# A change to a kernel

A Trainium2 kernel in raw Bass. Each change is traced through the code before it is run; then its result is given, and at the end why.

## The inputs

From the reference program:

~~~python
kernel_name = 'mk_gnn_ffn_d1_gnn_r32_e8da1f'
~~~

The reference program's inputs, by name, type and shape:

~~~text
x: float32 [3125, 256]
src: int32 [53125]
dst: int32 [53125]
L0_gnn_eps: float32 [1]
L0_gnn_W1: float32 [256, 512]
L0_gnn_b1: float32 [512]
L0_gnn_W2: float32 [512, 256]
L0_gnn_b2: float32 [256]
L0_gnn_gamma: float32 [256]
L0_gnn_beta: float32 [256]
L0_ffn_Wg: float32 [256, 8]
L0_ffn_bg: float32 [8]
L0_ffn_W1: float32 [8, 256, 1024]
L0_ffn_b1: float32 [8, 1024]
L0_ffn_W2: float32 [8, 1024, 256]
L0_ffn_b2: float32 [8, 256]
~~~

## The kernel

This version passes the check below. Parts that the changes do not touch are left out, as marked.

~~~python
import concourse.bass as bass
from concourse import mybir
from contextlib import ExitStack
def gnn_moe_block(nc, x, src, dst, eps, g_w1, g_b1, g_w2, g_b2, gamma, beta,
                  wg, bg, e_w1, e_b1, e_w2, e_b2, out):
    fp32 = mybir.dt.float32
    i32 = mybir.dt.int32
    ALU = mybir.AluOpType
    ACT = mybir.ActivationFunctionType
    AX = mybir.AxisListType
    N, D = x.shape
    E = src.shape[0]
    NE, _, H = e_w1.shape
    GH = g_w1.shape[1]
    P = 128
    K = D // P
    GM = GH // P
    EM = H // P
    T = -(-N // P)
    NP = T * P
    LAST = N - (T - 1) * P
    CH = 4
    GE = CH * P
    G = -(-E // GE)
    GFULL = E // GE
    GREST = E - GFULL * GE
    W = 64
    SLOTS = 8
    BANKS = 4
    assert G % SLOTS == 0 and G <= P and GREST > 0
    FAR = 8192.0
    PIECE = 5
    NPIECE = T // PIECE
    MC = 256
    MG = -(-N // MC)
    AC = MG * MC
    MLAST = N - (MG - 1) * MC
    IT = G // SLOTS
    assert NP + W <= AC
    RT = 256
    RH = RT // P
    CAP = (-(-N // RT) + 1) * RT
    ROW = D + 4
    META = D
    BIG = 1.0e6
    BN_EPS = 1e-5
    WOPS = 7
    xn_dram = nc.dram_tensor("xn_dram", [NP, D], fp32, kind="Internal").ap()
    slots_dram = nc.dram_tensor("slots_dram", [NE * CAP, ROW], fp32, kind="Internal").ap()
    y_dram = nc.dram_tensor("y_dram", [2 * NP, D], fp32, kind="Internal").ap()
    ctx = ExitStack()
    with ctx:
        def sb(name, shape, dt=fp32):
            return ctx.enter_context(nc.sbuf_tensor(name, shape, dt))
        def sem(name):
            return ctx.enter_context(nc.semaphore(name))
        x_sb = sb("x_sb", [P, T, D])
        xn = sb("xn", [P, T, ROW])
        agg = sb("agg", [P, K, AC])
        ident = sb("ident", [P, P])
        ones = sb("ones", [P, P])
        upper = sb("upper", [P, P])
# ... lines 63 to 85 left out
        ahead = sb("ahead", [P, G])
        tab_mlp = sb("tab_mlp", [P, IT + 2], i32)
# ... lines 88 to 95 left out
        gw1 = xn_flat[:, 0:K * GH].rearrange("p (k h) -> p k h", h=GH)
        gw2 = xn_flat[:, K * GH:K * GH + GM * D].rearrange("p (m d) -> p m d", d=D)
        hid = xn_flat[:, K * GH + GM * D:K * GH + GM * D + GM * MC].rearrange("p (m c) -> p m c", c=MC)
# ... lines 99 to 102 left out
        NB = NE * EM + GM + 3 * K
# ... lines 104 to 107 left out
        bgb = sb("bgb", [P, NE])
# ... lines 109 to 111 left out
        lg = sb("lg", [P, T, NE])
        lg2 = sb("lg2", [P, T, NE])
        eqs = sb("eqs", [P, T, NE])
        m1 = sb("m1", [P, T, NE])
        m2 = sb("m2", [P, T, NE])
        msum = sb("msum", [P, T, NE])
        tot = sb("tot", [P, T, NE])
        incl = sb("incl", [P, T, NE])
        posn = sb("posn", [P, T, NE])
        v1 = sb("v1", [P, T])
        v2 = sb("v2", [P, T])
        r1 = sb("r1", [P, T])
        r2 = sb("r2", [P, T])
        ex = sb("ex", [P, T])
        w1v = sb("w1v", [P, T])
        w2v = sb("w2v", [P, T])
        valid = sb("valid", [P, T])
        novalid = sb("novalid", [P, T])
        posf = sb("posf", [P, 2, T])
        posi = sb("posi", [P, 2, T], i32)
        rank_e = sb("rank_e", [P, NE])
        eoff = sb("eoff", [P, NE])
        tok = sb("tok", [P, T])
# ... lines 135 to 137 left out
        tab_tile = sb("tab_tile", [P, NE + 1], i32)
# ... lines 139 to 154 left out
        ps = [ctx.enter_context(nc.psum_tensor(f"ps{b}", [P, 512], fp32)) for b in range(8)]
# ... lines 156 to 159 left out
        pads_set, x_pad_set, consts, pool_seq, dve_seq, act_seq = (
            sem(n) for n in ("pads_set", "x_pad_set", "consts", "pool_seq", "dve_seq", "act_seq"))
        dst_ready, src_ready, lists_T, table_ready, bias_T, bias_ready = (
            sem(n) for n in ("dst_ready", "src_ready", "lists_T", "table_ready", "bias_T", "bias_ready"))
        mv_ready, rstd_ready, xn_ready, xn_T, agg_set = (
            sem(n) for n in ("mv_ready", "rstd_ready", "xn_ready", "xn_T", "agg_set"))
        slot_free, idx_ready, near_ready, onehot_ready, win_mm, win_done = (
            sem(n) for n in ("slot_free", "idx_ready", "near_ready", "onehot_ready", "win_mm", "win_done"))
        rows_in = [sem(f"rows_in{s}") for s in range(SLOTS)]
        mm1_done, relu_done, mm2_done, h_done, bn_ready, bn_var, bn_rstd = (
            sem(n) for n in ("mm1_done", "relu_done", "mm2_done", "h_done", "bn_ready", "bn_var", "bn_rstd"))
        bn_applied, h_T, res_done, mv2_ready, rstd2_ready, xn2_ready, xn2_T, xT_ready, gate_done = (
            sem(n) for n in ("bn_applied", "h_T", "res_done", "mv2_ready", "rstd2_ready", "xn2_ready", "xn2_T",
                             "xT_ready", "gate_done"))
        diff_ready, exp_ready, mask_ready, rank_mm, route_ready, slots_in, pads_in = (
            sem(n) for n in ("diff_ready", "exp_ready", "mask_ready", "rank_mm", "route_ready", "slots_in", "pads_in"))
        xs_in, xs_T, xsT_ready, meta_ready, e_mm1, gelu_done, e_mm2, expert_done, wsel_ready, y_ready, ybuf_free = (
            sem(n) for n in ("xs_in", "xs_T", "xsT_ready", "meta_ready", "e_mm1", "gelu_done", "e_mm2",
                             "expert_done", "wsel_ready", "y_ready", "ybuf_free"))
        pe_waited = sem("pe_waited")
        pool_waited, shift_ready = sem("pool_waited"), sem("shift_ready")
        y_out, y_seq, bn_chunks = sem("y_out"), sem("y_seq"), sem("bn_chunks")
        y_in = [sem(f"y_in{q}") for q in range(NPIECE)]
        out_ready, out_stored = sem("out_ready"), sem("out_stored")
        block = ctx.enter_context(nc.Block())
        def rows_of(t0, t1):
            return slice(t0 * P, t1 * P)
        def piece_io(eng, sems, load, t0, t1, dram, tile):
            full = min(t1, T - 1)
            a, b = tile[:, t0:full, 0:D], dram[rows_of(t0, full), :].rearrange("(t p) d -> p t d", p=P)
            eng.dma_start(*((a, b) if load else (b, a))).then_inc(sems, 16)
            if t1 == T:
                a, b = tile[0:LAST, T - 1, 0:D], dram[(T - 1) * P:N, :]
                eng.dma_start(*((a, b) if load else (b, a))).then_inc(sems, 16)
        def table(eng, tab, i, lo, hi):
            return eng.value_load(tab[0:1, bass.ds(i, 1)], min_val=lo, max_val=hi)
        MAXSTEP = G * (NP // W + 1) + 1
        MAXTILE = NE * (-(-N // RT)) + 1
        def window(first, step, first_step, most):
            return nc.s_assert_within(first + (step - first_step) * W, 0, most,
                                      skip_runtime_bounds_check_because="a window starts at or before the last node")
        def extra_steps(eng, s0, s1, body):
            with eng.If(s1 > s0 + 1):
                with eng.Fori(s0 + 1, s1) as s:
                    body(s)
            eng.nop()
        def y_pair(t0, t1):
            second = agg[:, :, :].rearrange("p k n -> p (k n)")[:, 0:T * D].rearrange("p (t d) -> p t d", d=D)
            return xn[:, t0:t1, 0:D], second[:, t0:t1, :]
        def copy_xT(act, t):
            act.wait_ge(xn2_T, t + 1)
            if t >= 2:
                act.wait_ge(gate_done, t - 1)
            act.activation(xT[t % 2][:, :, :], ps[4 + t % 2][:, 0:K * P].rearrange("p (k c) -> p k c", c=P), ACT.Copy)\
               .then_inc(xT_ready, 1)
        def complete_columns(eng, i, body):
            n0 = table(eng, tab_mlp, IT + 1 - i, 0, MG)
            n1 = table(eng, tab_mlp, IT - i, 0, MG)
            with eng.If(n1 > n0):
                with eng.Fori(n0, n1) as n:
                    body(n)
            eng.nop()
        def remaining_columns(eng, body):
            n0 = table(eng, tab_mlp, 1, 0, MG)
            with eng.If(n0 < MG - 1):
                with eng.Fori(n0, MG - 1) as n:
                    body(n)
            eng.nop()
# ... lines 228 to 291 left out
        def _(pool):
# ... lines 293 to 317 left out
            pool.iota(tok[:, :], pattern=[[P, T]], base=0, channel_multiplier=1,
                      allow_small_or_imprecise_dtypes=True).then_inc(consts, 1)
            pool.memset(padrow[:, :, :], 0.0).then_inc(consts, 1)
            pool.wait_ge(consts, 11)
            pool.memset(padrow[:, :, META + 3:META + 4], BIG).then_inc(consts, 1)
            def row_scales(t0, t1, ready, count, done):
                pool.wait_ge(ready, count)
                pool.tensor_scalar(veps[:, t0:t1], mv[:, t0:t1, 1], BN_EPS, None, ALU.add).then_inc(pool_seq, 1)
                pool.tensor_scalar(nmean[:, t0:t1], mv[:, t0:t1, 0], -1.0, None, ALU.mult).then_inc(pool_seq, 1)
                pool.wait_ge(pool_seq, seq[0] + 2)
                pool.tensor_tensor(rstd[:, t0:t1], veps[:, t0:t1], halves[:, t0:t1], ALU.pow).then_inc(pool_seq, 1)
                seq[0] += 3
                pool.wait_ge(pool_seq, seq[0])
                pool.tensor_tensor(nbias[:, t0:t1], nmean[:, t0:t1], rstd[:, t0:t1], ALU.mult).then_inc(done, 1)
            seq = [5]
            for q in range(NPIECE):
                row_scales(q * PIECE, (q + 1) * PIECE, mv_ready, (q + 1) * PIECE, rstd_ready)
            pool.wait_ge(xn_stored, 16 * NPIECE)
            with pool.Fori(0, G // SLOTS) as i:
                for s in range(SLOTS):
                    pool.wait_ge(idx_ready, i * SLOTS + s + 1)
                    pool.sem_inc(pool_waited, 1)
                    for c in range(CH):
                        pool.indirect_dma_start(out=rows[s][:, c, :], out_offset=None, in_=xn_dram[:, :],
                                                in_offset=bass.IndirectOffsetOnAxis(ap=idx[s][:, c:c + 1], axis=0))\
                            .then_inc(rows_in[s], 16)
            pool.wait_ge(bn_var, K)
            pool.tensor_scalar(bnsh[:, :], bnmv[:, :, 1], BN_EPS, None, ALU.add).then_inc(pool_seq, 1)
            seq[0] += 1
            pool.wait_ge(pool_seq, seq[0])
            pool.tensor_tensor(bnsc[:, :], bnsh[:, :], halves[:, 0:K], ALU.pow).then_inc(bn_rstd, 1)
            for q in range(NPIECE):
                row_scales(q * PIECE, (q + 1) * PIECE, mv2_ready, (q + 1) * PIECE, rstd2_ready)
            pool.wait_ge(route_ready, 1)
            for t in range(T):
                for k in range(2):
                    pool.indirect_dma_start(out=slots_dram[:, :], in_=xn[:, t, :], in_offset=None,
                                            out_offset=bass.IndirectOffsetOnAxis(ap=posi[:, k, t:t + 1], axis=0),
                                            bounds_check=NE * CAP - 1, oob_is_err=False).then_inc(slots_in, 16)
            pool.sem_inc(ybuf_free, 1)
            for e in range(NE):
                j0 = table(pool, tab_tile, e, 1, MAXTILE)
                j1 = table(pool, tab_tile, e + 1, 1, MAXTILE)
                with pool.Fori(j0, j1) as j:
                    pool.wait_ge(y_ready, j)
                    pool.sem_inc(pool_waited, 1)
                    for a in range(RH):
                        pool.indirect_dma_start(out=y_dram[:, :], in_=ysb[:, a, :], in_offset=None,
                                                out_offset=bass.IndirectOffsetOnAxis(ap=desti[:, a:a + 1], axis=0),
                                                bounds_check=2 * NP - 1, oob_is_err=False).then_inc(y_out, 16)
                    pool.wait_ge(y_out, j * (16 * RH))
                    pool.sem_inc(ybuf_free, 1)
        @block.scalar
        def _(act):
            for b in range(2):
                act.dma_start(w1s[b][:, :, :], e_w1[b].rearrange("(k p) h -> p k h", p=P)).then_inc(l_w[b], 16)
                act.dma_start(w2s[b][:, :, :], e_w2[b].rearrange("(m p) d -> p m d", p=P)).then_inc(l_w[b], 16)
            act.dma_start(epsb[:, :], eps.rearrange("(a e) -> a e", a=1).broadcast_to((P, 1))).then_inc(l_small, 16)
            def normalise(t, ready, done):
                act.activation(xn[:, t, 0:D], x_sb[:, t, :], ACT.Identity,
                               bias=nbias[:, t:t + 1], scale=rstd[:, t:t + 1]).then_inc(done, 1)
# ... lines 379 to 384 left out
            with act.Fori(0, G // SLOTS) as i:
                for s in range(SLOTS):
                    g = i * SLOTS + s
                    s0 = table(act, tab_step, g, 1, MAXSTEP)
                    s1 = table(act, tab_step, g + 1, 1, MAXSTEP)
                    act.wait_ge(slot_free, g + 1)
                    act.activation(idx[s][:, :], srcT[:, bass.ds(g * CH, CH)], ACT.Copy).then_inc(idx_ready, 1)
                    def one_hot(step, shifts):
                        for c in range(CH):
                            act.activation(onehot[s][:, c, :], iota_w[:, :], ACT.Abs, bias=shifts(c)).then_inc(near_ready, 1)
                        act.wait_ge(near_ready, step * CH)
                        act.activation(onehot[s][:, :, :], onehot[s][:, :, :], ACT.Relu, scale=-1.0, bias=1.0)\
                           .then_inc(onehot_ready, 1)
                    def extra(step):
                        act.wait_ge(win_done, step)
                        k = nc.s_assert_within(step - s0, 0, NP // W - 1,
                                               skip_runtime_bounds_check_because="a span has at most NP / W windows")
                        act.activation(near_k[:, :], below[:, bass.ds(g * CH, CH)], ACT.Identity,
                                       bias=win_off[:, bass.ds(k, 1)]).then_inc(shift_ready, 1)
                        act.wait_ge(shift_ready, step)
                        one_hot(step, lambda c: near_k[:, c:c + 1])
# ... lines 406 to 411 left out
                    cols = slice(q * PIECE * P, (q + 1) * PIECE * P)
                    act.activation(agg[:, k, cols], agg[:, k, cols], ACT.Identity,
                                   bias=bnsh[:, k:k + 1], scale=bnsc[:, k:k + 1]).then_inc(bn_applied, 1)
            for q in range(NPIECE):
                act.wait_ge(rstd2_ready, q + 1)
                if q == 0:
                    act.wait_ge(xn_T, T)
                for t in range(q * PIECE, (q + 1) * PIECE):
                    normalise(t, rstd2_ready, xn2_ready)
                    if t >= 2:
                        copy_xT(act, t - 2)
            for t in range(T - 2, T):
                copy_xT(act, t)
            act.wait_ge(diff_ready, 1)
            act.activation(ex[:, :], v2[:, :], ACT.Exp).then_inc(exp_ready, 1)
            act.wait_ge(route_ready, 1)
            act.sem_inc(gelu_done, EM)
            for e in range(NE):
# ... lines 430 to 443 left out
        def _(dve):
            chain = [0]
            def link(ins):
                chain[0] += 1
                ins.then_inc(dve_seq, 1)
                dve.wait_ge(dve_seq, chain[0])
            dve.memset(x_sb[:, T - 1, :], 0.0).then_inc(x_pad_set, 1)
            dve.memset(agg[:, :, NP:AC], 0.0).then_inc(agg_set, 1)
            dve.wait_ge(l_edges, 64)
            dve.wait_ge(consts, 1)
            dve.tensor_copy(src_f[:, :], src_i[:, :]).then_inc(src_ready, 1)
            link(dve.tensor_copy(dst_f[:, :], dst_i[:, :]))
            dve.tensor_reduce(dminmax[:, 0:1], dst_f[:, :], AX.X, ALU.min).then_inc(dst_ready, 1)
            link(dve.scalar_tensor_tensor(out=dst_real[:, :], in0=dst_f[:, :], scalar=float(NP), in1=dst_f[:, :],
                                          op0=ALU.is_lt, op1=ALU.mult))
# ... lines 459 to 462 left out
            def row_stats(q, done):
                for t in range(q * PIECE, (q + 1) * PIECE):
                    ins = dve.bn_stats(stats[:, t, :], x_sb[:, t, :])
                link(ins)
                for t in range(q * PIECE, (q + 1) * PIECE):
                    dve.bn_aggr(mv[:, t, :], stats[:, t, :]).then_inc(done, 1)
            def set_agg(t):
                dve.wait_ge(xn_T, t + 1)
                dve.tensor_scalar(agg[:, :, t * P:(t + 1) * P],
                                  ps[4 + t % 4][:, 0:K * P].rearrange("p (k c) -> p k c", c=P),
                                  self_w[:, 0:1], None, ALU.mult).then_inc(agg_set, 1)
            dve.wait_ge(l_small, 16 * 8)
            self_w = epsb
            link(dve.tensor_scalar_add(epsb[:, :], epsb[:, :], 1.0))
            for q in range(NPIECE):
                dve.wait_ge(l_x[q], 32 if q == NPIECE - 1 else 16)
                row_stats(q, mv_ready)
            dve.wait_ge(lists_T, 3)
# ... lines 481 to 495 left out
            link(dve.tensor_copy(tab_step[:, 1:G + 1], rem[:, :]))
            link(dve.tensor_copy(tab_win[:, :], wmin[:, :]))
            link(dve.tensor_tensor_scan(ahead[:, :], ones[:, 0:G], ps[2][:, 256:256 + G], float(NP), ALU.mult, ALU.min))
            link(dve.tensor_copy(tab_mlp[:, 1:IT + 1], ahead[:, :].rearrange("p (i s) -> p i s", s=SLOTS)[:, :, SLOTS - 1]))
            link(dve.tensor_scalar(tab_mlp[:, 1:IT + 1], tab_mlp[:, 1:IT + 1], MC.bit_length() - 1, None,
                                   ALU.arith_shift_right))
            link(dve.memset(tab_mlp[:, 0:1], MG))
# ... lines 503 to 512 left out
            dve.sem_inc(relu_done, GM)
            dve.sem_inc(h_done, K)
            def mlp_out(n, real):
                for m in range(GM):
                    if m % 2 == 0:
                        dve.wait_ge(mm1_done, n * (GM // 2) + m // 2 + 1)
                    dve.tensor_scalar(hid[:, m, :], ps[4 + m // 2][:, m % 2 * MC:(m % 2 + 1) * MC],
                                      bcol[:, B_G1 + m:B_G1 + m + 1], 0.0, ALU.add, ALU.max).then_inc(relu_done, 1)
                dve.wait_ge(mm2_done, n + 1)
                for k in range(K):
                    dve.tensor_scalar(agg[:, k, bass.ds(n * MC, MC)], ps[6][:, k * MC:(k + 1) * MC],
                                      bcol[:, B_G2 + k:B_G2 + k + 1], None, ALU.add).then_inc(h_done, 1)
                for k in range(K):
                    dve.wait_ge(h_done, n * K + K + k + 1)
                    dve.bn_stats(bnst[:, k, bass.ds(n, 1), :].rearrange("p a b -> p (a b)"),
                                 agg[:, k, bass.ds(n * MC, real)]).then_inc(bn_chunks, 1)
            with dve.Fori(0, IT) as i:
                complete_columns(dve, i, lambda n: mlp_out(n, MC))
                for s in range(SLOTS):
                    g = i * SLOTS + s
                    s0 = table(dve, tab_step, g, 1, MAXSTEP)
                    s1 = table(dve, tab_step, g + 1, 1, MAXSTEP)
                    w0 = table(dve, tab_win, g, 0, NP - 1)
                    def add(step):
                        cols = bass.ds(window(w0, step, s0, NP), W)
                        dve.wait_ge(win_mm, step)
                        dve.wait_ge(win_done, step)
                        dve.tensor_tensor(agg[:, :, cols], agg[:, :, cols],
                                          ps[s % BANKS][:, 0:K * W].rearrange("p (k w) -> p k w", w=W), ALU.add)\
                           .then_inc(win_done, 1)
# ... lines 543 to 547 left out
            mlp_out(MG - 1, MLAST)
            dve.wait_ge(bn_chunks, K * MG)
            for k in range(K):
                dve.bn_aggr(bnmv[:, k, :], bnst[:, k, :, :].rearrange("p a b -> p (a b)")).then_inc(bn_var, 1)
            dve.wait_ge(bn_rstd, 1)
            link(dve.tensor_tensor(bnsc[:, :], bnsc[:, :], bcol[:, B_GA:B_GA + K], ALU.mult))
            link(dve.tensor_tensor(bnsh[:, :], bnmv[:, :, 0], bnsc[:, :], ALU.mult))
            dve.tensor_tensor(bnsh[:, :], bcol[:, B_BE:B_BE + K], bnsh[:, :], ALU.subtract).then_inc(bn_ready, 1)
            for q in range(NPIECE):
                for t in range(q * PIECE, (q + 1) * PIECE):
                    dve.wait_ge(h_T, t + 1)
                    dve.tensor_tensor(x_sb[:, t, :], x_sb[:, t, :], ps[t % 4][:, 0:D], ALU.add).then_inc(res_done, 1)
                dve.wait_ge(res_done, (q + 1) * PIECE)
                row_stats(q, mv2_ready)
            dve.wait_ge(gate_done, T)
            all_e = (P, T, NE)
            rk = rank_e[:, :].unsqueeze(1).broadcast_to(all_e)
            vd = valid[:, :].unsqueeze(2).broadcast_to(all_e)
            link(dve.tensor_tensor(lg[:, :, :], ps[7][:, 0:T * NE].rearrange("p (t e) -> p t e", e=NE),
                                   bgb[:, :].unsqueeze(1).broadcast_to(all_e), ALU.add))
            def choose(logits, v, r, m):
                link(dve.tensor_reduce(v[:, :], logits[:, :, :], AX.X, ALU.max))
                link(dve.tensor_tensor(eqs[:, :, :], logits[:, :, :], v[:, :].unsqueeze(2).broadcast_to(all_e), ALU.is_equal))
                link(dve.tensor_tensor(eqs[:, :, :], eqs[:, :, :], rk, ALU.mult))
                link(dve.tensor_reduce(r[:, :], eqs[:, :, :], AX.X, ALU.max))
                link(dve.tensor_tensor(m[:, :, :], rk, r[:, :].unsqueeze(2).broadcast_to(all_e), ALU.is_equal))
            choose(lg, v1, r1, m1)
            link(dve.scalar_tensor_tensor(out=lg2[:, :, :], in0=m1[:, :, :], scalar=-3.0e38, in1=lg[:, :, :],
                                          op0=ALU.mult, op1=ALU.add))
            choose(lg2, v2, r2, m2)
            dve.tensor_tensor(v2[:, :], v2[:, :], v1[:, :], ALU.subtract).then_inc(diff_ready, 1)
            link(dve.tensor_tensor(m1[:, :, :], m1[:, :, :], vd, ALU.mult))
            link(dve.tensor_tensor(m2[:, :, :], m2[:, :, :], vd, ALU.mult))
            dve.tensor_tensor(msum[:, :, :], m1[:, :, :], m2[:, :, :], ALU.add).then_inc(mask_ready, 1)
            dve.wait_ge(exp_ready, 1)
            link(dve.tensor_scalar_add(w1v[:, :], ex[:, :], 1.0))
            link(dve.reciprocal(w1v[:, :], w1v[:, :]))
            link(dve.tensor_tensor(w2v[:, :], ex[:, :], w1v[:, :], ALU.mult))
            link(dve.tensor_copy(xn[:, :, META + 0], w1v[:, :]))
            link(dve.tensor_copy(xn[:, :, META + 1], w2v[:, :]))
            link(dve.tensor_scalar(xn[:, :, META + 2], r1[:, :], -1.0, float(NE), ALU.mult, ALU.add))
            link(dve.tensor_copy(xn[:, :, META + 3], tok[:, :]))
            dve.wait_ge(rank_mm, 2)
            link(dve.tensor_copy(tot[:, :, :], ps[6][:, 256:256 + T * NE].rearrange("p (t e) -> p t e", e=NE)))
            for e in range(NE):
                last = dve.tensor_tensor_scan(incl[:, :, e], ones[:, 0:T], tot[:, :, e], 0.0, ALU.mult, ALU.add)
            link(last)
            link(dve.tensor_tensor(posn[:, :, :], incl[:, :, :], tot[:, :, :], ALU.subtract))
            link(dve.tensor_tensor(posn[:, :, :], posn[:, :, :],
                                   ps[6][:, 0:T * NE].rearrange("p (t e) -> p t e", e=NE), ALU.add))
            link(dve.tensor_tensor(posn[:, :, :], posn[:, :, :], eoff[:, :].unsqueeze(1).broadcast_to(all_e), ALU.add))
            link(dve.tensor_scalar(novalid[:, :], valid[:, :], -BIG, BIG, ALU.mult, ALU.add))
            for k, m in ((0, m1), (1, m2)):
                link(dve.tensor_tensor(eqs[:, :, :], m[:, :, :], posn[:, :, :], ALU.mult))
                link(dve.tensor_reduce(posf[:, k, :], eqs[:, :, :], AX.X, ALU.add))
                link(dve.tensor_tensor(posf[:, k, :], posf[:, k, :], novalid[:, :], ALU.add))
            link(dve.tensor_copy(posi[:, :, :], posf[:, :, :]))
            link(dve.tensor_copy(cnt[:, :], incl[:, T - 1, :]))
            link(dve.tensor_tensor(padf[:, :], cnt[:, :], eoff[:, :], ALU.add))
            link(dve.tensor_copy(tab_pad[:, :], padf[:, :]))
# ... lines 608 to 616 left out
            def take_tile(j, jm):
                dve.wait_ge(xs_T, jm + 1)
                dve.tensor_copy(xsT[:, :, :].rearrange("p k c -> p (k c)"), ps[4][:, :]).then_inc(xsT_ready, 1)
                dve.wait_ge(ybuf_free, j)
                dve.tensor_copy(meta[:, bass.ds(jm % 2, 1), :].rearrange("p o (a c) -> p (o a) c", c=4),
                                xs[:, :, META:META + 4]).then_inc(meta_ready, 1)
            dve.wait_ge(l_gw, 48)
            dve.sem_inc(y_seq, RH)
            dve.sem_inc(wsel_ready, WOPS)
            take_tile(1, 1)
            for e in range(NE):
                j0 = table(dve, tab_tile, e, 1, MAXTILE)
                j1 = table(dve, tab_tile, e + 1, 1, MAXTILE)
                with dve.Fori(j0, j1) as j:
# ... lines 631 to 633 left out
                    dve.wait_ge(meta_ready, j + 1)
                    dve.tensor_scalar(is1[:, :], mt[:, :, 2], float(e), None, ALU.is_equal).then_inc(wsel_ready, 1)
                    dve.wait_ge(wsel_ready, base + 1)
                    dve.tensor_scalar(not1[:, :], is1[:, :], -1.0, 1.0, ALU.mult, ALU.add).then_inc(wsel_ready, 1)
# ... lines 638 to 653 left out
            for q in range(NPIECE):
                t0, t1 = q * PIECE, (q + 1) * PIECE
                dve.wait_ge(y_in[q], 64 if q == NPIECE - 1 else 32)
                for y in y_pair(t0, t1):
                    link(dve.tensor_tensor(x_sb[:, t0:t1, :], x_sb[:, t0:t1, :], y, ALU.add))
                dve.sem_inc(out_ready, 1)
        @block.tensor
        def _(pe):
# ... lines 662 to 665 left out
            for b, lst in ((0, dst_f), (1, src_f)):
                for c in range(CH):
                    ins = pe.transpose(ps[b][:, c * G:(c + 1) * G], lst[:, c * P:(c + 1) * P], ident[0:G, 0:G])
                ins.then_inc(lists_T, 1)
            for k in range(2):
                ins = pe.matmul(ps[2][:, k * P:k * P + G], dspread[:, k, :], ident[0:G, 0:G], start=True, stop=True)
            ins.then_inc(lists_T, 1)
            pe.wait_ge(l_small, 16 * 8)
            pe.transpose(ps[3][:, 0:NB], brows[:, :], ident[0:NB, 0:NB]).then_inc(bias_T, 1)
            def transpose_rows(t, bank, done):
                for k in range(K):
                    ins = pe.transpose(ps[bank][:, k * P:(k + 1) * P], xn[:, t, k * P:(k + 1) * P], ident[:, :])
                ins.then_inc(done, 1)
            for t in range(T):
                pe.wait_ge(xn_ready, t + 1)
                if t >= 4:
                    pe.wait_ge(agg_set, t - 2)
                transpose_rows(t, 4 + t % 4, xn_T)
            def mlp(n):
                for m in range(GM):
                    if m % 2 == 0:
                        pe.wait_ge(relu_done, n * GM + m + 2)
                    for k in range(K):
                        ins = pe.matmul(ps[4 + m // 2][:, m % 2 * MC:(m % 2 + 1) * MC], gw1[:, k, m * P:(m + 1) * P],
                                        agg[:, k, bass.ds(n * MC, MC)], start=(k == 0), stop=(k == K - 1))
                    if m % 2 == 1:
                        ins.then_inc(mm1_done, 1)
                pe.wait_ge(h_done, n * K + K)
                for k in range(K):
                    for m in range(GM):
                        if k == 0:
                            pe.wait_ge(relu_done, n * GM + GM + m + 1)
                        ins = pe.matmul(ps[6][:, k * MC:(k + 1) * MC], gw2[:, m, k * P:(k + 1) * P], hid[:, m, :],
                                        start=(m == 0), stop=(m == GM - 1))
                ins.then_inc(mm2_done, 1)
            pe.wait_ge(table_ready, 1)
            pe.wait_ge(l_gw, 48)
            with pe.Fori(0, IT) as i:
                pe.wait_ge(slot_free, i * SLOTS + SLOTS)
                pe.sem_inc(pe_waited, 1)
                complete_columns(pe, i, mlp)
                for s in range(SLOTS):
                    g = i * SLOTS + s
                    s0 = table(pe, tab_step, g, 1, MAXSTEP)
                    s1 = table(pe, tab_step, g + 1, 1, MAXSTEP)
                    def product(step):
                        pe.wait_ge(onehot_ready, step)
                        for k in range(K):
                            for c in range(CH):
                                ins = pe.matmul(ps[s % BANKS][:, k * W:(k + 1) * W], rows[s][:, c, k * P:(k + 1) * P],
                                                onehot[s][:, c, :], start=(c == 0), stop=(c == CH - 1))
                        ins.then_inc(win_mm, 1)
                    pe.wait_ge(slot_free, g + SLOTS - BANKS + 1)
                    pe.wait_ge(rows_in[s], (i + 1) * (16 * CH))
                    product(s0)
                    extra_steps(pe, s0, s1, product)
            pe.wait_ge(slot_free, SLOTS + G)
            remaining_columns(pe, mlp)
            mlp(MG - 1)
            def gate(t):
                pe.wait_ge(xT_ready, t + 1)
                for k in range(K):
                    ins = pe.matmul(ps[7][:, t * NE:(t + 1) * NE], xT[t % 2][:, k, :], wgs[:, k, :],
                                    start=(k == 0), stop=(k == K - 1))
                ins.then_inc(gate_done, 1)
            for q in range(NPIECE):
                pe.wait_ge(bn_applied, (q + 1) * K)
                for t in range(q * PIECE, (q + 1) * PIECE):
                    if t >= 4:
                        pe.wait_ge(res_done, t - 3)
                    for k in range(K):
                        ins = pe.transpose(ps[t % 4][:, k * P:(k + 1) * P], agg[:, k, t * P:(t + 1) * P], ident[:, :])
                    ins.then_inc(h_T, 1)
            for t in range(T):
                pe.wait_ge(xn2_ready, t + 1)
                if t >= 2:
                    pe.wait_ge(xT_ready, t - 1)
                transpose_rows(t, 4 + t % 2, xn2_T)
                if t >= 1:
                    gate(t - 1)
            gate(T - 1)
            pe.wait_ge(mask_ready, 1)
            pe.matmul(ps[6][:, 0:T * NE], upper[:, :], msum[:, :, :].rearrange("p t e -> p (t e)"),
                      start=True, stop=True).then_inc(rank_mm, 1)
            pe.matmul(ps[6][:, 256:256 + T * NE], ones[:, :], msum[:, :, :].rearrange("p t e -> p (t e)"),
                      start=True, stop=True).then_inc(rank_mm, 1)
            def transpose_tile(jm):
                pe.wait_ge(xs_in, jm * 16)
                for a in range(RH):
                    for k in range(K):
                        ins = pe.transpose(ps[4][:, k * RT + a * P:k * RT + (a + 1) * P],
                                           xs[:, a, k * P:(k + 1) * P], ident[:, :])
                ins.then_inc(xs_T, 1)
            pe.wait_ge(route_ready, 1)
            pe.sem_inc(xs_T, 1)
            pe.sem_inc(e_mm1, EM)
            pe.sem_inc(e_mm2, 1)
            transpose_tile(1)
            for e in range(NE):
# ... lines 765 to 768 left out
                with pe.Fori(j0, j1) as j:
                    pe.wait_ge(xsT_ready, j)
                    for m in range(EM):
                        if m >= 4:
                            pe.wait_ge(gelu_done, j * EM + m - 3)
                        for k in range(K):
                            ins = pe.matmul(ps[m % 4][:, 0:RT], w1s[b][:, k, m * P:(m + 1) * P], xsT[:, k, :],
                                            start=(k == 0), stop=(k == K - 1))
                        ins.then_inc(e_mm1, 1)
                    transpose_tile(j + 1)
                    pe.wait_ge(y_seq, j * RH)
# ... lines 780 to 787 left out
_INS = ['x', 'src', 'dst', 'L0_gnn_eps', 'L0_gnn_W1', 'L0_gnn_b1', 'L0_gnn_W2', 'L0_gnn_b2', 'L0_gnn_gamma',
        'L0_gnn_beta', 'L0_ffn_Wg', 'L0_ffn_bg', 'L0_ffn_W1', 'L0_ffn_b1', 'L0_ffn_W2', 'L0_ffn_b2']
def kernel(**inputs):
# ... lines 791 to 796 left out
    for name in _INS:
        a = np.ascontiguousarray(inputs[name])
        arrays[f"in_{name}"] = a
        args.append(nc.dram_tensor(f"in_{name}", a.shape, mybir.dt.from_np(a.dtype), kind="ExternalInput").ap())
    x = inputs['x']
    args.append(nc.dram_tensor("out_x", x.shape, mybir.dt.from_np(np.dtype('float32')), kind="ExternalOutput").ap())
# ... lines 803 to 806 left out
~~~

## The check

Each version is built for the chip and then run in the instruction-level simulator with its race detector on. The run must end, and the outputs must be finite and agree with the reference within bounds. A version can fail by a data race, a semaphore race, a deadlock, NaN or inf, wrong values, a read of memory that it has not written, or a refusal by the build. The simulator fills memory that was never written with NaN and refuses most reads of bytes that still belong to an earlier tile.

## Change 1, to the kernel above

~~~diff
--- before.py
+++ after.py
@@ -31,12 +31,12 @@
     FAR = 8192.0
     PIECE = 5
     NPIECE = T // PIECE
-    MC = 256
-    MG = -(-N // MC)
-    AC = MG * MC
+    MC = 128
+    MG = NP // MC
+    AC = NP + W
     MLAST = N - (MG - 1) * MC
-    IT = G // SLOTS
-    assert NP + W <= AC
+    CK = 4
+    IT = G // CK
     RT = 256
     RH = RT // P
     CAP = (-(-N // RT) + 1) * RT
@@ -176,7 +176,7 @@
         xs_in, xs_T, xsT_ready, meta_ready, e_mm1, gelu_done, e_mm2, expert_done, wsel_ready, y_ready, ybuf_free = (
             sem(n) for n in ("xs_in", "xs_T", "xsT_ready", "meta_ready", "e_mm1", "gelu_done", "e_mm2",
                              "expert_done", "wsel_ready", "y_ready", "ybuf_free"))
-        pe_waited = sem("pe_waited")
+        pe_waited, piece_routed = sem("pe_waited"), sem("piece_routed")
         pool_waited, shift_ready = sem("pool_waited"), sem("shift_ready")
         y_out, y_seq, bn_chunks = sem("y_out"), sem("y_seq"), sem("bn_chunks")
         y_in = [sem(f"y_in{q}") for q in range(NPIECE)]
@@ -346,14 +346,19 @@
             seq[0] += 1
             pool.wait_ge(pool_seq, seq[0])
             pool.tensor_tensor(bnsc[:, :], bnsh[:, :], halves[:, 0:K], ALU.pow).then_inc(bn_rstd, 1)
-            for q in range(NPIECE):
-                row_scales(q * PIECE, (q + 1) * PIECE, mv2_ready, (q + 1) * PIECE, rstd2_ready)
+            def scatter(q):
+                pool.wait_ge(piece_routed, q + 1)
+                for t in range(q * PIECE, (q + 1) * PIECE):
+                    for k in range(2):
+                        pool.indirect_dma_start(out=slots_dram[:, :], in_=xn[:, t, :], in_offset=None,
+                                                out_offset=bass.IndirectOffsetOnAxis(ap=posi[:, k, t:t + 1], axis=0),
+                                                bounds_check=NE * CAP - 1, oob_is_err=False).then_inc(slots_in, 16)
+            for q in range(NPIECE + 1):
+                if q < NPIECE:
+                    row_scales(q * PIECE, (q + 1) * PIECE, mv2_ready, (q + 1) * PIECE, rstd2_ready)
+                if q >= 1:
+                    scatter(q - 1)
             pool.wait_ge(route_ready, 1)
-            for t in range(T):
-                for k in range(2):
-                    pool.indirect_dma_start(out=slots_dram[:, :], in_=xn[:, t, :], in_offset=None,
-                                            out_offset=bass.IndirectOffsetOnAxis(ap=posi[:, k, t:t + 1], axis=0),
-                                            bounds_check=NE * CAP - 1, oob_is_err=False).then_inc(slots_in, 16)
             pool.sem_inc(ybuf_free, 1)
             for e in range(NE):
                 j0 = table(pool, tab_tile, e, 1, MAXTILE)
@@ -412,18 +417,18 @@
                     cols = slice(q * PIECE * P, (q + 1) * PIECE * P)
                     act.activation(agg[:, k, cols], agg[:, k, cols], ACT.Identity,
                                    bias=bnsh[:, k:k + 1], scale=bnsc[:, k:k + 1]).then_inc(bn_applied, 1)
-            for q in range(NPIECE):
-                act.wait_ge(rstd2_ready, q + 1)
-                if q == 0:
-                    act.wait_ge(xn_T, T)
-                for t in range(q * PIECE, (q + 1) * PIECE):
-                    normalise(t, rstd2_ready, xn2_ready)
-                    if t >= 2:
-                        copy_xT(act, t - 2)
-            for t in range(T - 2, T):
-                copy_xT(act, t)
-            act.wait_ge(diff_ready, 1)
-            act.activation(ex[:, :], v2[:, :], ACT.Exp).then_inc(exp_ready, 1)
+            act.wait_ge(xn_T, T)
+            for q in range(NPIECE + 1):
+                if q < NPIECE:
+                    act.wait_ge(rstd2_ready, q + 1)
+                    for t in range(q * PIECE, (q + 1) * PIECE):
+                        normalise(t, rstd2_ready, xn2_ready)
+                if q >= 1:
+                    for t in range((q - 1) * PIECE, q * PIECE):
+                        copy_xT(act, t)
+                    act.wait_ge(diff_ready, q)
+                    piece = slice((q - 1) * PIECE, q * PIECE)
+                    act.activation(ex[:, piece], v2[:, piece], ACT.Exp).then_inc(exp_ready, 1)
             act.wait_ge(route_ready, 1)
             act.sem_inc(gelu_done, EM)
             for e in range(NE):
@@ -496,7 +501,7 @@
             link(dve.tensor_copy(tab_step[:, 1:G + 1], rem[:, :]))
             link(dve.tensor_copy(tab_win[:, :], wmin[:, :]))
             link(dve.tensor_tensor_scan(ahead[:, :], ones[:, 0:G], ps[2][:, 256:256 + G], float(NP), ALU.mult, ALU.min))
-            link(dve.tensor_copy(tab_mlp[:, 1:IT + 1], ahead[:, :].rearrange("p (i s) -> p i s", s=SLOTS)[:, :, SLOTS - 1]))
+            link(dve.tensor_copy(tab_mlp[:, 1:IT + 1], ahead[:, :].rearrange("p (i s) -> p i s", s=CK)[:, :, CK - 1]))
             link(dve.tensor_scalar(tab_mlp[:, 1:IT + 1], tab_mlp[:, 1:IT + 1], MC.bit_length() - 1, None,
                                    ALU.arith_shift_right))
             link(dve.memset(tab_mlp[:, 0:1], MG))
@@ -513,10 +518,9 @@
             dve.sem_inc(relu_done, GM)
             dve.sem_inc(h_done, K)
             def mlp_out(n, real):
+                dve.wait_ge(mm1_done, n + 1)
                 for m in range(GM):
-                    if m % 2 == 0:
-                        dve.wait_ge(mm1_done, n * (GM // 2) + m // 2 + 1)
-                    dve.tensor_scalar(hid[:, m, :], ps[4 + m // 2][:, m % 2 * MC:(m % 2 + 1) * MC],
+                    dve.tensor_scalar(hid[:, m, :], ps[4][:, m * MC:(m + 1) * MC],
                                       bcol[:, B_G1 + m:B_G1 + m + 1], 0.0, ALU.add, ALU.max).then_inc(relu_done, 1)
                 dve.wait_ge(mm2_done, n + 1)
                 for k in range(K):
@@ -526,9 +530,10 @@
                     dve.wait_ge(h_done, n * K + K + k + 1)
                     dve.bn_stats(bnst[:, k, bass.ds(n, 1), :].rearrange("p a b -> p (a b)"),
                                  agg[:, k, bass.ds(n * MC, real)]).then_inc(bn_chunks, 1)
-            with dve.Fori(0, IT) as i:
-                complete_columns(dve, i, lambda n: mlp_out(n, MC))
+            with dve.Fori(0, G // SLOTS) as i:
                 for s in range(SLOTS):
+                    if s % CK == 0:
+                        complete_columns(dve, i * (SLOTS // CK) + s // CK, lambda n: mlp_out(n, MC))
                     g = i * SLOTS + s
                     s0 = table(dve, tab_step, g, 1, MAXSTEP)
                     s1 = table(dve, tab_step, g + 1, 1, MAXSTEP)
@@ -553,55 +558,69 @@
             link(dve.tensor_tensor(bnsc[:, :], bnsc[:, :], bcol[:, B_GA:B_GA + K], ALU.mult))
             link(dve.tensor_tensor(bnsh[:, :], bnmv[:, :, 0], bnsc[:, :], ALU.mult))
             dve.tensor_tensor(bnsh[:, :], bcol[:, B_BE:B_BE + K], bnsh[:, :], ALU.subtract).then_inc(bn_ready, 1)
-            for q in range(NPIECE):
+            def residual(q):
                 for t in range(q * PIECE, (q + 1) * PIECE):
                     dve.wait_ge(h_T, t + 1)
                     dve.tensor_tensor(x_sb[:, t, :], x_sb[:, t, :], ps[t % 4][:, 0:D], ALU.add).then_inc(res_done, 1)
                 dve.wait_ge(res_done, (q + 1) * PIECE)
                 row_stats(q, mv2_ready)
-            dve.wait_ge(gate_done, T)
-            all_e = (P, T, NE)
-            rk = rank_e[:, :].unsqueeze(1).broadcast_to(all_e)
-            vd = valid[:, :].unsqueeze(2).broadcast_to(all_e)
-            link(dve.tensor_tensor(lg[:, :, :], ps[7][:, 0:T * NE].rearrange("p (t e) -> p t e", e=NE),
-                                   bgb[:, :].unsqueeze(1).broadcast_to(all_e), ALU.add))
-            def choose(logits, v, r, m):
-                link(dve.tensor_reduce(v[:, :], logits[:, :, :], AX.X, ALU.max))
-                link(dve.tensor_tensor(eqs[:, :, :], logits[:, :, :], v[:, :].unsqueeze(2).broadcast_to(all_e), ALU.is_equal))
-                link(dve.tensor_tensor(eqs[:, :, :], eqs[:, :, :], rk, ALU.mult))
-                link(dve.tensor_reduce(r[:, :], eqs[:, :, :], AX.X, ALU.max))
-                link(dve.tensor_tensor(m[:, :, :], rk, r[:, :].unsqueeze(2).broadcast_to(all_e), ALU.is_equal))
-            choose(lg, v1, r1, m1)
-            link(dve.scalar_tensor_tensor(out=lg2[:, :, :], in0=m1[:, :, :], scalar=-3.0e38, in1=lg[:, :, :],
-                                          op0=ALU.mult, op1=ALU.add))
-            choose(lg2, v2, r2, m2)
-            dve.tensor_tensor(v2[:, :], v2[:, :], v1[:, :], ALU.subtract).then_inc(diff_ready, 1)
-            link(dve.tensor_tensor(m1[:, :, :], m1[:, :, :], vd, ALU.mult))
-            link(dve.tensor_tensor(m2[:, :, :], m2[:, :, :], vd, ALU.mult))
-            dve.tensor_tensor(msum[:, :, :], m1[:, :, :], m2[:, :, :], ALU.add).then_inc(mask_ready, 1)
-            dve.wait_ge(exp_ready, 1)
-            link(dve.tensor_scalar_add(w1v[:, :], ex[:, :], 1.0))
-            link(dve.reciprocal(w1v[:, :], w1v[:, :]))
-            link(dve.tensor_tensor(w2v[:, :], ex[:, :], w1v[:, :], ALU.mult))
-            link(dve.tensor_copy(xn[:, :, META + 0], w1v[:, :]))
-            link(dve.tensor_copy(xn[:, :, META + 1], w2v[:, :]))
-            link(dve.tensor_scalar(xn[:, :, META + 2], r1[:, :], -1.0, float(NE), ALU.mult, ALU.add))
-            link(dve.tensor_copy(xn[:, :, META + 3], tok[:, :]))
-            dve.wait_ge(rank_mm, 2)
-            link(dve.tensor_copy(tot[:, :, :], ps[6][:, 256:256 + T * NE].rearrange("p (t e) -> p t e", e=NE)))
-            for e in range(NE):
-                last = dve.tensor_tensor_scan(incl[:, :, e], ones[:, 0:T], tot[:, :, e], 0.0, ALU.mult, ALU.add)
-            link(last)
-            link(dve.tensor_tensor(posn[:, :, :], incl[:, :, :], tot[:, :, :], ALU.subtract))
-            link(dve.tensor_tensor(posn[:, :, :], posn[:, :, :],
-                                   ps[6][:, 0:T * NE].rearrange("p (t e) -> p t e", e=NE), ALU.add))
-            link(dve.tensor_tensor(posn[:, :, :], posn[:, :, :], eoff[:, :].unsqueeze(1).broadcast_to(all_e), ALU.add))
-            link(dve.tensor_scalar(novalid[:, :], valid[:, :], -BIG, BIG, ALU.mult, ALU.add))
-            for k, m in ((0, m1), (1, m2)):
-                link(dve.tensor_tensor(eqs[:, :, :], m[:, :, :], posn[:, :, :], ALU.mult))
-                link(dve.tensor_reduce(posf[:, k, :], eqs[:, :, :], AX.X, ALU.add))
-                link(dve.tensor_tensor(posf[:, k, :], posf[:, k, :], novalid[:, :], ALU.add))
-            link(dve.tensor_copy(posi[:, :, :], posf[:, :, :]))
+            PE8 = (P, PIECE, NE)
+            rk = rank_e[:, :].unsqueeze(1).broadcast_to(PE8)
+            def route(q):
+                t0, t1 = q * PIECE, (q + 1) * PIECE
+                vd = valid[:, t0:t1].unsqueeze(2).broadcast_to(PE8)
+                dve.wait_ge(gate_done, t1)
+                link(dve.tensor_tensor(lg[:, t0:t1, :], ps[7][:, t0 * NE:t1 * NE].rearrange("p (t e) -> p t e", e=NE),
+                                       bgb[:, :].unsqueeze(1).broadcast_to(PE8), ALU.add))
+                def choose(logits, v, r, m):
+                    link(dve.tensor_reduce(v[:, t0:t1], logits[:, t0:t1, :], AX.X, ALU.max))
+                    link(dve.tensor_tensor(eqs[:, t0:t1, :], logits[:, t0:t1, :],
+                                           v[:, t0:t1].unsqueeze(2).broadcast_to(PE8), ALU.is_equal))
+                    link(dve.tensor_tensor(eqs[:, t0:t1, :], eqs[:, t0:t1, :], rk, ALU.mult))
+                    link(dve.tensor_reduce(r[:, t0:t1], eqs[:, t0:t1, :], AX.X, ALU.max))
+                    link(dve.tensor_tensor(m[:, t0:t1, :], rk, r[:, t0:t1].unsqueeze(2).broadcast_to(PE8), ALU.is_equal))
+                choose(lg, v1, r1, m1)
+                link(dve.scalar_tensor_tensor(out=lg2[:, t0:t1, :], in0=m1[:, t0:t1, :], scalar=-3.0e38,
+                                              in1=lg[:, t0:t1, :], op0=ALU.mult, op1=ALU.add))
+                choose(lg2, v2, r2, m2)
+                dve.tensor_tensor(v2[:, t0:t1], v2[:, t0:t1], v1[:, t0:t1], ALU.subtract).then_inc(diff_ready, 1)
+                dve.tensor_tensor(m1[:, t0:t1, :], m1[:, t0:t1, :], vd, ALU.mult)
+                link(dve.tensor_tensor(m2[:, t0:t1, :], m2[:, t0:t1, :], vd, ALU.mult))
+                dve.tensor_tensor(msum[:, t0:t1, :], m1[:, t0:t1, :], m2[:, t0:t1, :], ALU.add).then_inc(mask_ready, 1)
+                dve.wait_ge(exp_ready, q + 1)
+                link(dve.tensor_scalar_add(w1v[:, t0:t1], ex[:, t0:t1], 1.0))
+                link(dve.reciprocal(w1v[:, t0:t1], w1v[:, t0:t1]))
+                dve.tensor_copy(xn[:, t0:t1, META + 0], w1v[:, t0:t1])
+                dve.tensor_tensor(xn[:, t0:t1, META + 1], ex[:, t0:t1], w1v[:, t0:t1], ALU.mult)
+                dve.tensor_scalar(xn[:, t0:t1, META + 2], r1[:, t0:t1], -1.0, float(NE), ALU.mult, ALU.add)
+                dve.tensor_copy(xn[:, t0:t1, META + 3], tok[:, t0:t1])
+                dve.wait_ge(rank_mm, 2 * (q + 1))
+                link(dve.tensor_copy(tot[:, t0:t1, :], ps[6][:, 256:256 + PIECE * NE].rearrange("p (t e) -> p t e", e=NE)))
+                for e in range(NE):
+                    so_far = incl[:, t0 - 1, e:e + 1] if q else 0.0
+                    last = dve.tensor_tensor_scan(incl[:, t0:t1, e], ones[:, 0:PIECE], tot[:, t0:t1, e], so_far,
+                                                  ALU.mult, ALU.add)
+                link(last)
+                link(dve.tensor_tensor(posn[:, t0:t1, :], incl[:, t0:t1, :], tot[:, t0:t1, :], ALU.subtract))
+                link(dve.tensor_tensor(posn[:, t0:t1, :], posn[:, t0:t1, :],
+                                       ps[6][:, 0:PIECE * NE].rearrange("p (t e) -> p t e", e=NE), ALU.add))
+                link(dve.tensor_tensor(posn[:, t0:t1, :], posn[:, t0:t1, :],
+                                       eoff[:, :].unsqueeze(1).broadcast_to(PE8), ALU.add))
+                if q == 0:
+                    link(dve.tensor_scalar(novalid[:, :], valid[:, :], -BIG, BIG, ALU.mult, ALU.add))
+                dve.tensor_tensor(eqs[:, t0:t1, :], m1[:, t0:t1, :], posn[:, t0:t1, :], ALU.mult)
+                link(dve.tensor_tensor(lg2[:, t0:t1, :], m2[:, t0:t1, :], posn[:, t0:t1, :], ALU.mult))
+                dve.tensor_reduce(posf[:, 0, t0:t1], eqs[:, t0:t1, :], AX.X, ALU.add)
+                link(dve.tensor_reduce(posf[:, 1, t0:t1], lg2[:, t0:t1, :], AX.X, ALU.add))
+                link(dve.tensor_tensor(posf[:, :, t0:t1], posf[:, :, t0:t1],
+                                       novalid[:, t0:t1].unsqueeze(1).broadcast_to((P, 2, PIECE)), ALU.add))
+                link(dve.tensor_copy(posi[:, :, t0:t1], posf[:, :, t0:t1]))
+                dve.sem_inc(piece_routed, 1)
+            residual(0)
+            for q in range(NPIECE):
+                if q + 1 < NPIECE:
+                    residual(q + 1)
+                route(q)
             link(dve.tensor_copy(cnt[:, :], incl[:, T - 1, :]))
             link(dve.tensor_tensor(padf[:, :], cnt[:, :], eoff[:, :], ALU.add))
             link(dve.tensor_copy(tab_pad[:, :], padf[:, :]))
@@ -682,14 +701,12 @@
                     pe.wait_ge(agg_set, t - 2)
                 transpose_rows(t, 4 + t % 4, xn_T)
             def mlp(n):
+                pe.wait_ge(relu_done, n * GM + GM)
                 for m in range(GM):
-                    if m % 2 == 0:
-                        pe.wait_ge(relu_done, n * GM + m + 2)
                     for k in range(K):
-                        ins = pe.matmul(ps[4 + m // 2][:, m % 2 * MC:(m % 2 + 1) * MC], gw1[:, k, m * P:(m + 1) * P],
+                        ins = pe.matmul(ps[4][:, m * MC:(m + 1) * MC], gw1[:, k, m * P:(m + 1) * P],
                                         agg[:, k, bass.ds(n * MC, MC)], start=(k == 0), stop=(k == K - 1))
-                    if m % 2 == 1:
-                        ins.then_inc(mm1_done, 1)
+                ins.then_inc(mm1_done, 1)
                 pe.wait_ge(h_done, n * K + K)
                 for k in range(K):
                     for m in range(GM):
@@ -700,11 +717,12 @@
                 ins.then_inc(mm2_done, 1)
             pe.wait_ge(table_ready, 1)
             pe.wait_ge(l_gw, 48)
-            with pe.Fori(0, IT) as i:
-                pe.wait_ge(slot_free, i * SLOTS + SLOTS)
-                pe.sem_inc(pe_waited, 1)
-                complete_columns(pe, i, mlp)
+            with pe.Fori(0, G // SLOTS) as i:
                 for s in range(SLOTS):
+                    if s % CK == 0:
+                        pe.wait_ge(slot_free, i * SLOTS + s + SLOTS)
+                        pe.sem_inc(pe_waited, 1)
+                        complete_columns(pe, i * (SLOTS // CK) + s // CK, mlp)
                     g = i * SLOTS + s
                     s0 = table(pe, tab_step, g, 1, MAXSTEP)
                     s1 = table(pe, tab_step, g + 1, 1, MAXSTEP)
@@ -728,7 +746,7 @@
                     ins = pe.matmul(ps[7][:, t * NE:(t + 1) * NE], xT[t % 2][:, k, :], wgs[:, k, :],
                                     start=(k == 0), stop=(k == K - 1))
                 ins.then_inc(gate_done, 1)
-            for q in range(NPIECE):
+            def transpose_h(q):
                 pe.wait_ge(bn_applied, (q + 1) * K)
                 for t in range(q * PIECE, (q + 1) * PIECE):
                     if t >= 4:
@@ -736,19 +754,26 @@
                     for k in range(K):
                         ins = pe.transpose(ps[t % 4][:, k * P:(k + 1) * P], agg[:, k, t * P:(t + 1) * P], ident[:, :])
                     ins.then_inc(h_T, 1)
-            for t in range(T):
-                pe.wait_ge(xn2_ready, t + 1)
-                if t >= 2:
-                    pe.wait_ge(xT_ready, t - 1)
-                transpose_rows(t, 4 + t % 2, xn2_T)
-                if t >= 1:
-                    gate(t - 1)
-            gate(T - 1)
-            pe.wait_ge(mask_ready, 1)
-            pe.matmul(ps[6][:, 0:T * NE], upper[:, :], msum[:, :, :].rearrange("p t e -> p (t e)"),
-                      start=True, stop=True).then_inc(rank_mm, 1)
-            pe.matmul(ps[6][:, 256:256 + T * NE], ones[:, :], msum[:, :, :].rearrange("p t e -> p (t e)"),
-                      start=True, stop=True).then_inc(rank_mm, 1)
+            def gate_piece(q):
+                for t in range(q * PIECE, (q + 1) * PIECE):
+                    pe.wait_ge(xn2_ready, t + 1)
+                    if t >= 2:
+                        pe.wait_ge(xT_ready, t - 1)
+                    transpose_rows(t, 4 + t % 2, xn2_T)
+                    if t > q * PIECE:
+                        gate(t - 1)
+                gate((q + 1) * PIECE - 1)
+            def rank_piece(q):
+                pe.wait_ge(mask_ready, q + 1)
+                m = msum[:, q * PIECE:(q + 1) * PIECE, :].rearrange("p t e -> p (t e)")
+                pe.matmul(ps[6][:, 0:PIECE * NE], upper[:, :], m, start=True, stop=True).then_inc(rank_mm, 1)
+                pe.matmul(ps[6][:, 256:256 + PIECE * NE], ones[:, :], m, start=True, stop=True).then_inc(rank_mm, 1)
+            transpose_h(0)
+            for q in range(NPIECE):
+                if q + 1 < NPIECE:
+                    transpose_h(q + 1)
+                gate_piece(q)
+                rank_piece(q)
             def transpose_tile(jm):
                 pe.wait_ge(xs_in, jm * 16)
                 for a in range(RH):
~~~

### Trace

1. Hunks in order.
- Constants: `MC` 256→128, `MG = NP // MC`, `AC = NP + W`, new `CK = 4`, `IT = G // CK`; sizes of `agg`, `hid`, `tab_mlp`.
- New semaphore `piece_routed`.
- Pool: the scatter into `slots_dram` goes per piece behind `piece_routed`; reads `xn`, `posi`.
- ACT: `normalise` of piece q, then `copy_xT` and Exp of piece q-1; `xn2_T`, `gate_done`, `xT_ready`, `diff_ready`, `exp_ready`.
- DVE: `tab_mlp` stride `CK`; `mlp_out` reads `ps[4]` alone, with one `mm1_done` per block; `complete_columns` twice per trip.
- DVE: `residual(q)`, `route(q)`; `ps[7]`, `ps[6]`, several `link`s dropped.
- PE: `mlp` into `ps[4]`; checkpoint every 4 slots; `transpose_h`, `gate_piece`, `rank_piece`.

2. Shapes. `ps[4][:, :]` (512 columns) fills `xsT` of K·RT columns with RT=256, so K=2 and D=256. The old `ps[4 + m // 2]` stays below `ps[6]` only for GM ≤ 4, so GM·128 ≤ 512 fits one bank. `ps[6][:, k*MC:(k+1)*MC]` spans 256 columns. MG = T and `MLAST` = LAST, so the last block ends at column NP ≤ AC. A window starts at most at NP and ends at NP+64 = AC. The memset `agg[:, :, NP:AC]` writes those 64 columns. The `second` view needs T·256 ≤ 2·(T·128+64), which holds. `agg` and `hid` shrink. The declaration of `bnst` is left out and is not judged.

3. MLP counters. DVE presets `relu_done` = GM and `h_done` = K. `mlp(0)` waits `relu_done ≥ GM`, met by the preset. `mlp(1)` waits 2·GM, which needs all GM reads of `ps[4]` by block 0, so the bank is free. `mlp(MG-1)` waits MG·GM likewise. `mm1_done` rises once per block, on the last matmul, and DVE waits n+1. The Trainium skill, "PSUM — Partial Sum Buffer", states that matmuls start and complete in program order, so that increment covers all m. The groups m=0..3 are each closed before the next `start`, so the cleared bits do not disturb finished data.

4. Checkpoints. The index `i*2 + s//4` runs 0..IT-1 and reads `tab_mlp[IT+1-i]` and `[IT-i]`, within IT+2 entries. PE and DVE use the same index. PE waits `slot_free ≥ i*8+s+8`; the old form at s=0 was i·8+8, and the final wait is `SLOTS + G`. This fits a preset of SLOTS plus one per finished group, so the wait means groups below g are added. The increments lie in left-out lines. The shift becomes `(128).bit_length()-1` = 7, matching MC.

5. ACT order. Does ACT wait on anything that needs its own later work? Trip q=0: `normalise` t=0..4, so `xn2_ready` = 5. Trip q=1: wait `rstd2_ready ≥ 2`, `normalise` 5..9, `copy_xT` 0..4, wait `diff_ready ≥ 1`, Exp. `rstd2_ready` = 2 needs Pool's `row_scales(1)`, which stands before `scatter(0)` and waits `mv2_ready ≥ 10`. DVE gives that in `residual(1)`, ahead of `route(0)`; it needs `h_T ≥ 10` from `transpose_h(1)`, ahead of `gate_piece(0)`. All are met without routing.

6. PE and ACT in `gate_piece(0)`. PE transposes t=0, then t=1, then `gate(0)` waits `xT_ready ≥ 1`, given by `copy_xT(0)` after `xn2_T ≥ 1`. t=2 waits `xT_ready ≥ 1`, freeing `ps[4]`; `copy_xT(2)` waits `gate_done ≥ 1`, freeing `xT[0]`. `gate(4)` brings `gate_done` to 5. At t=5 PE waits `xT_ready ≥ 4`, which frees `ps[5]`; `copy_xT(5)` waits `gate_done ≥ 4`. The pairings are intact across the piece edge.

7. Full cycle. `route(0)`: `gate_done ≥ 5`, `diff_ready` 1, `mask_ready` 1, then `exp_ready ≥ 1` (ACT, straight after its copies), then `rank_mm ≥ 2` from `rank_piece(0)`. It ends with `piece_routed` = 1. PE then runs `transpose_h(2)`, whose t=14 waits `res_done ≥ 11`; DVE reaches `residual(2)` after `route(0)`. Pool does `scatter(0)`, then `row_scales(2)`; ACT trip 2 follows. On the last trip ACT runs q=NPIECE with copies and Exp only, `route(NPIECE-1)` waits `rank_mm ≥ 2·NPIECE`, and Pool ends with `scatter(NPIECE-1)`. No wait is left unmet, so there is no deadlock.

8. Bank `ps[7]`. Can `gate(5)` write it while `route(0)` reads it? The read is the first instruction of `route(0)`. `gate(5)` comes after `rank_piece(0)`, which waits `mask_ready ≥ 1`, raised after the linked read. That wait orders them.

9. Bank `ps[6]`. Can `rank_piece(1)` overwrite it before `route(0)` has read it? It waits `mask_ready ≥ 2`, raised in `route(1)`, after both linked reads in `route(0)`. For `rank_piece(0)`, the last MLP read precedes it through `h_done`, the `bn_stats` wait and later links. 5·NE ≤ 256 follows from the old T·NE ≤ 256.

10. Scatter. `xn[:, t, 0:D]` is written by ACT and reaches Pool through `xn2_ready`, `gate_done`, the links and `piece_routed`. The four META writes carry no increment, but a linked `tot` copy follows them, and `posi` is linked before `dve.sem_inc(piece_routed, 1)`. The dropped `route_ready` wait covers left-out lines 608–616; the `slots_in` total is unchanged.

11. Dropped links, read-after-write. `m1*vd` is unlinked; `link(m2*vd)` follows, and `msum` reads `m1` after that wait. The Trainium skill, "VectorE: DVE Perf Modes", warns that a same-engine read-after-write is unsafe without a semaphore or an intervening op; here both stand between. The `eqs`/`lg2` pair and the two `posf` reduces have the same form: the second of each pair is linked before the readers. `incl[:, t0-1, e:e+1]` was written in the previous `route` under `link(last)`.

12. `v1` and `v2` around `diff_ready`. `v2 - v1` follows the links of `choose`. Exp reads `v2[:, piece]` after `diff_ready ≥ q`, and later routes write other columns. `ex` is read after `exp_ready ≥ q+1`. Write-after-read on `m1`: its reader `lg2` was linked. On `lg2` and `eqs`: the readers in `choose` were linked.

13. `msum` carries only `mask_ready`, and DVE never rereads it in the printed lines. `m1` and `m2` are only read afterwards.

14. Values. Position = running total before t, plus rank within the tile, plus `eoff`. The scan seed `incl[t0-1]` carries the total across pieces, and `cnt` reads `incl[:, T-1]`. The seed is an fp32 `[P,1]` SBUF operand starting at partition 0, like the other inputs. The Trainium skill names a pointer scalar for `tensor_tensor_scan`. `novalid` is written at q=0 before its first read. `w2v` is now unwritten and unread in the printed lines.

15. Semaphore race? `piece_routed`, `diff_ready`, `mask_ready` and `exp_ready` each have one producing engine and rise in order. `rank_mm ≥ 2(q+1)` cannot be filled by a later piece, which needs `mask_ready` q+2. One more semaphore is small against the 256 on the core, of which some are reserved.

16. Weighing. No printed line gives a cycle, an unordered bank access or a wrong index. The riskiest new access is Pool's early scatter of `xn[:, t, :]` with unlinked META writes, ordered by `link(dve.tensor_copy(posi...))` and `pool.wait_ge(piece_routed, q + 1)`. Next come the unlinked DVE pairs, closed by the link on the second of each. Residual risk lies in the left-out lines, chiefly the pad handling in `slots_dram`. The forecast is a pass.

Verdict before the run: it passes the check (chance of passing: 62 in 100).

### Result

The version passed the check.

## Why change 1 passed

A near version failed with a data race:

~~~text
RaceCondition: Single-core race (core 0)
READ(tab_tile) without proper synchronization with prior op WRITE(tab_tile) which is DVE instruction #695, but this READ is only synchronized with DVE instructions through #689.
Prior Instruction I-4157 : DVE TensorScalarPtr wait:S[dve_seq]>=160 out=[dt.int32@tab_tile_set:[[9, 128], [1, 8]]] in=[dt.int32@tab_tile_set:[[9, 128], [1, 8]], 8] op0=AluOpType.arith_shift_right reverse0=False op1=AluOpType.bypass reverse1=False apply_transpose=False is_tensor_scalar_addr=False is_scalar_tensor_tensor=False is_tensor_tensor_scan=False negate_second_output=False  update:S[dve_seq]++1
[cut]
~~~

From that version to this one:

~~~diff
--- before.py
+++ after.py
@@ -359,4 +359,5 @@
                 if q >= 1:
                     scatter(q - 1)
+            pool.wait_ge(route_ready, 1)
             pool.sem_inc(ybuf_free, 1)
             for e in range(NE):
~~~

The change splits routing into pieces, so the scatter into `slots_dram` moves behind `pool.wait_ge(piece_routed, q + 1)`. In the old code `pool.wait_ge(route_ready, 1)` stood in front of that scatter and did a second job: it held back Pool's later `table(pool, tab_tile, e, 1, MAXTILE)` loads. The change keeps that wait, now after the last `scatter` and before `pool.sem_inc(ybuf_free, 1)`.

`piece_routed` cannot replace it. DVE raises it at the end of `route(q)`, and the printed `route` never writes `tab_tile`. That write is not printed; it likely lies in the left-out lines after the `tab_pad` copy, together with the increment of `route_ready`.

The near version lacks only this wait. Its message reports READ(tab_tile) synchronized with DVE through #689, while the write is #695 (I-4157, the `arith_shift_right` by 8), six instructions later. The reading engine is cut from the message; the one differing line is a Pool wait, and the version with it passes, so the unordered read is Pool's `table` load; #689 is likely the end of the last `route`.

The rule comes from the message and from the Trainium skill, "Trainium Architecture — The Big Picture": engines synchronize only through semaphores, so a read on another engine needs a wait that covers the write. On a chip, Pool could load unfinished loop bounds (not run).

The trace in hindsight. The pass was reached without closing the risk the near version exposes. Step 10 is false in "The dropped `route_ready` wait": `pool.wait_ge(route_ready, 1)` is an unchanged line of the diff, dropped only from in front of the scatter, and still guards Pool's `tab_tile` loads. No step traced those loads; step 16 ranked the early scatter riskiest. Steps 7 to 9 and step 11 carried the forecast and recount correctly, as do the other sentences of step 10 that rest on printed lines. Step 4 (`slot_free` preset and increments), step 2 (`bnst`) and step 10 (`slots_in` waiters) rested on left-out lines. The run settles those, the pad handling in `slots_dram` and the pointer seed of the scan for the simulator on these inputs only.

To carry over. When a whole-phase wait is replaced by a per-piece wait in front of moved work, list every later read on that engine that the old wait also covered, table loads for loop bounds included. Check that a wait covering their last write still precedes them.
